# A change to a kernel

A Trainium2 kernel in Tile. Each change is traced through the code before it is run; then its result is given, and at the end why.

## The inputs

From the reference program:

~~~python
kernel_name = 'mk_adj_resnorm_d4_adj_256_cd95d4'
~~~

The reference program's inputs, by name, type and shape:

~~~text
x: float32 [128, 64, 256]
adj: float32 [64, 64]
L0_gnn_W: float32 [256, 256]
L0_gnn_a: float32 [512, 1]
L1_gnn_W_lin: float32 [256, 256]
L1_gnn_W_val: float32 [256, 256]
L1_gnn_a: float32 [4, 64]
L1_gnn_W_out: float32 [256, 256]
L1_gnn_src: int32 [512]
L1_gnn_dst: int32 [512]
L2_gnn_W1: float32 [512, 256]
L2_gnn_b1: float32 [512]
L2_gnn_g1: float32 [512]
L2_gnn_be1: float32 [512]
L2_gnn_W2: float32 [256, 512]
L2_gnn_b2: float32 [256]
L2_gnn_g2: float32 [256]
L2_gnn_be2: float32 [256]
L3_gnn_Wg0: float32 [256, 256]
L3_gnn_bg0: float32 [256]
L3_gnn_Wg1: float32 [256, 256]
L3_gnn_bg1: float32 [256]
L3_gnn_Wih: float32 [4, 1024, 256]
L3_gnn_Whh: float32 [4, 1024, 256]
L3_gnn_bih: float32 [4, 1024]
L3_gnn_bhh: float32 [4, 1024]
~~~

## The kernel

This version passes the check below. Parts that the changes do not touch are left out, as marked.

~~~python
from contextlib import ExitStack
import concourse.bass as bass
import concourse.tile as tile
from concourse import mybir
from concourse.masks import make_identity
from concourse._compat import with_exitstack
F32 = mybir.dt.float32
F32R = mybir.dt.float32r
I32 = mybir.dt.int32
AF = mybir.ActivationFunctionType
OP = mybir.AluOpType
AX = mybir.AxisListType
# ... lines 13 to 16 left out
N = 64
# ... lines 18 to 20 left out
E = 512
EC = E // P
DH = 512
NQ = 16
PQ = 4
QT = 512
GQ = 8
BPS = 2
SROWS = BPS * GQ * HEADS
# ... lines 30 to 36 left out
def kernel_body(ctx: ExitStack, tc: tile.TileContext, i, out):
    nc = tc.nc
    const = ctx.enter_context(tc.tile_pool(name="const", bufs=1))
    small = ctx.enter_context(tc.tile_pool(name="small", bufs=4))
# ... lines 41 to 44 left out
    z_dram = [dram.tile([P, 2 * QT], F32, name=f"z_dram{q}") for q in range(NQ)]
    x3_dram = dram.tile([NB, N, D], F32, name="x3_dram")
    x2_dram = [dram.tile([P, PQ * D], F32, name=f"x2_dram{q}") for q in range(NQ)]
# ... lines 48 to 64 left out
    def rsqrt(dst, var, n):
        nc.vector.tensor_scalar_add(dst, var, LN_EPS)
        nc.gpsimd.tensor_tensor(dst, dst, mhalf[:, :n], OP.pow)
    def layernorm(dst, src, n, engine):
        st = small.tile([P, n, 6], F32, name="ln_st", bufs=5)
        mv = small.tile([P, n, 2], F32, name="ln_mv", bufs=5)
        both = small.tile([P, 2, n], F32, name="ln_rs", bufs=5)
        rs, ng = both[:, 0, :], both[:, 1, :]
        for r in range(n):
            nc.vector.bn_stats(st[:, r, :], src[:, r, :])
            nc.vector.bn_aggr(mv[:, r, :], st[:, r, :])
        rsqrt(rs, mv[:, :, 1], n)
        nc.vector.tensor_scalar_mul(ng, mv[:, :, 0], -1.0)
# ... lines 78 to 84 left out
    def given(do, *args, **more):
        traced = nc.cur_bb.bb.instructions
        first = len(traced)
        with ExitStack() as order:
            for e in latest.values():
                order.enter_context(tc.issue_after(e))
            r = do(*args, **more)
        for t in traced[first:]:
            if t.engine in (mybir.EngineType.PE, mybir.EngineType.DVE, mybir.EngineType.Activation,
                            mybir.EngineType.Pool):
                latest[t.engine] = t
        return r
    x_view = i["x"].rearrange("(q c p) d -> q p c d", c=PQ, p=P)
    with ExitStack() as two:
        A1 = two.enter_context(tc.tile_pool(name="main1", bufs=1)).tile([P, NQ - NA, 2 * QT], F32, name="A1")
# ... lines 100 to 103 left out
        vp = values.enter_context(tc.tile_pool(name="vp", bufs=1, side="right"))
# ... lines 105 to 120 left out
        class su:
            free = (NQ - NA) * 2 * QT
            @classmethod
            def tile(cls, shape, dtype, name):
# ... lines 125 to 132 left out
                elif len(shape) == 4:
# ... lines 134 to 181 left out
        def l0_a(q):
            L0[q] = {"x": xin.pop(q)}
# ... lines 184 to 224 left out
        def l0_e(q):
# ... lines 226 to 236 left out
            L0.pop(q)
            if q + 2 < NQ:
# ... lines 239 to 243 left out
        def l1_qv(q, c2):
# ... lines 245 to 247 left out
            for c in (2 * c2, 2 * c2 + 1):
# ... lines 249 to 257 left out
                for s in range(2):
# ... lines 259 to 261 left out
                    nc.scalar.activation(sp[r, s, c % 2, 0, q % BPS, c // 2, :], pq[r, D:], AF.Copy, scale=SLOPE)
# ... lines 263 to 265 left out
        def reduce_heads(four):
            q, b, _ = four[0]
            S = q // BPS
            if q % BPS == 0 and b == 0:
                pes[S] = bank([E], name="e", bufs=1)
            for k in range(KD):
                for q, b, u in reversed(four):
                    n, r0 = b % 2 * 2 + b // 2 % 2, (q % BPS * 2 + b // 4) * HEADS
                    nc.tensor.matmul(pes[S][n * CG:(n + 1) * CG, :],
# ... lines 275 to 285 left out
        def l1_softmax(S):
            pe = pes.pop(S)
            nc.tensor.matmul(pe, spads[S % 2], gath, start=False, stop=True)
# ... lines 289 to 296 left out
            sm[S] = e, up, dn
        def l1_sums(S):
            e, up, dn = sm[S]
            nc.vector.tensor_tensor_scan(up, keep, e, 0.0, OP.mult, OP.add)
            nc.vector.tensor_tensor_scan(dn[:, ::-1], seg[:, 1:][:, ::-1], up[:, ::-1], NEG, OP.add, OP.max)
        def l1_weights(S):
            e, up, dn = sm.pop(S)
            rows = []
            for row in (e, dn):
                p_ = bank([EC, P])
                for c in range(EC):
                    nc.tensor.transpose(p_[:, c, :], row[:, c * P:(c + 1) * P], ident)
                rows.append(p_)
            at = vp.tile([P, EC, SROWS], F32, name="at")
            rd = vp.tile([P, EC, SROWS], F32, name="rd")
            rd = rd.rearrange("p c (g r) -> p c g r", g=4)
            used = [t.rearrange("p c (g x r) -> p c x g r", g=4, x=2)[:, :, 0] for t in rows]
            nc.vector.reciprocal(rd, used[1])
            for c in range(EC):
                nc.vector.scalar_tensor_tensor(at[:, c, :].rearrange("p (g r) -> p g r", g=4), used[0][:, c],
                                               count[:, c:c + 1], rd[:, c], op0=OP.mult, op1=OP.mult)
            for c in range(EC):
                nc.gpsimd.indirect_dma_start(
                    out=table[S % 2][:, :], out_offset=bass.IndirectOffsetOnAxis(ap=place[:, c:c + 1], axis=0),
                    in_=at[:, c, :], in_offset=None)
            ld[S] = vp.tile([P, N, SROWS // 2], F32, name="ld")
            for s in range(2):
                half = table[S % 2][:PAIRS, :].rearrange("(d n) (s r) -> s d n r", n=N, s=2)[s]
                nc.sync.dma_start(ld[S][s * N:(s + 1) * N], half)
        def v_a(q):
            S, b = divmod(q, BPS)
            v = L1[q]["v"]
            am = vp.tile([P, PQ * HEADS, N], F32, name="am")
            nc.gpsimd.tensor_copy(am.rearrange("p (e r) n -> p e r n", e=2),
                                  ld[S].rearrange("p n (e b r) -> p b e r n", e=2, b=BPS)[:, b])
# ... lines 332 to 356 left out
        def v_c(q, one=True):
            x2 = L1.pop(q)["x2"]
            if one:
                both = bank([2, E], name="z", bufs=2)
                p_ = [both[:, s, :].rearrange("p (k c n) -> p k c n", k=KD, c=PQ) for s in range(2)]
# ... lines 362 to 371 left out
            if one:
                nc.scalar.activation(dst, both.rearrange("p s (b n) -> p s b n", n=N), AF.Copy)
# ... lines 374 to 393 left out
        ends = su.tile([P, 2, E], F32, name="ends")
# ... lines 395 to 421 left out
        def setup_ends():
            for n in range(2):
# ... lines 424 to 426 left out
                nc.vector.tensor_copy(ends[:, n, :], pe_)
# ... lines 428 to 433 left out
        def setup_gather():
            nc.vector.tensor_scalar(ohT, ends, node, None, op0=OP.is_equal)
# ... lines 436 to 444 left out
        def setup_signs():
            below = su.tile([P, KD], F32, name="below")
            nc.vector.tensor_scalar(below, acol, 0.0, None, op0=OP.is_lt)
            nc.vector.scalar_tensor_tensor(acol, acol, 0.0, below, op0=OP.is_gt, op1=OP.subtract)
# ... lines 449 to 485 left out
        def setup_segments():
            nc.vector.memset(seg, 0.0)
            nc.vector.tensor_tensor(seg[:, 1:E], ends[:, 0, 1:], ends[:, 0, :E - 1], OP.not_equal)
            nc.vector.tensor_scalar(keep, seg[:, :E], -1.0, 1.0, op0=OP.mult, op1=OP.add)
            nc.vector.tensor_scalar_mul(seg[:, 1:E], seg[:, 1:E], NEG)
        def setup_pairs():
            nc.vector.scalar_tensor_tensor(pair_r, ends[:, 1, :], float(N), ends[:, 0, :], op0=OP.mult, op1=OP.add)
# ... lines 493 to 528 left out
            nc.tensor.matmul(pd[:, 0:1], an, ones[:, 0:1], start=True, stop=True)
            nc.vector.tensor_add(deg[:, 2:3], deg[:, 0:1], pd[:, 0:1])
            nc.vector.tensor_sub(deg[:, 2:3], deg[:, 2:3], deg[:, 1:2])
            nc.gpsimd.tensor_tensor(deg[:, 3:4], deg[:, 2:3], mhalf[:, 0:1], OP.pow)
            dd = su.tile([P, P], F32, name="dd")
            nc.vector.tensor_scalar_mul(dd, ident, deg[:, 3:4])
            ph_ = bank([P])
            nc.tensor.matmul(ph_, an, dd, start=True, stop=True)
            nc.vector.tensor_scalar_mul(aht, ph_, deg[:, 3:4])
            pt = bank([P])
            nc.tensor.transpose(pt, bd, ident)
            nc.vector.tensor_copy(bdT, pt)
        setup = [setup_zero, setup_segments, setup_bias, setup_pairs]
        setup += [lambda c=c: setup_count(c) for c in range(EC)]
        setup += [setup_place, setup_adjacency]
        LAG = BPS + 1
        queue = []
        def step(do, n, *more):
            if not 0 <= n < NQ:
                return
            traced = nc.cur_bb.bb.instructions
            first = len(traced)
            if queue:
                with tc.issue_after(queue[-1]):
                    do(n, *more)
            else:
                do(n, *more)
            mine = [t for t in traced[first:] if t.engine == mybir.EngineType.PE]
            queue.extend(mine[-1:])
        def sums(q):
            reduce_heads([pend.pop(0) for _ in range(min(4, len(pend)))])
        for q in range(NQ):
            S = q // BPS - 1 if q % BPS == 0 else -1
            between = [
                [(l0_e, q + 1), (l0_a, q + 2)],
                [(sums, q if q else -1), (l1_softmax, S)],
                [(l1_sums, S), (l0_b, q + 2)],
                [(v_b, q - LAG - 1)],
                [(l1_weights, S), (l1_t, q + 1), (l0_c, q + 2)],
                [(sums, q), (l1_qv, q + 1, 0)],
                [(v_c, q - LAG - 1), (v_a, q - LAG)],
                [(l0_d, q + 2), (l1_qv, q + 1, 1)],
            ]
            for b in range(GQ):
                step(l1_graph, q, b)
                for do, n, *more in between[b]:
                    step(do, n, *more)
                if setup:
# ... lines 577 to 584 stand in the diff
        b1, g1, be1 = (vec(n, i[f"L2_gnn_{n}"], M1) for n in ("b1", "g1", "be1"))
        b2, g2, be2 = (vec(n, i[f"L2_gnn_{n}"], M2) for n in ("b2", "g2", "be2"))
        LAST = 4
        Z = [wb.tile([P, 2, QT], F32, name=f"Z{q}") for q in range(NQ - LAST)]
        st1 = wb.tile([P, M1, NQ, 6], F32, name="st1")
# ... lines 590 to 600 stand in the diff
        def hidden(q, m):
            return Z[q][:, m, :] if m < 2 else Aq(q)[:, (m - 2) * QT:(m - 1) * QT]
        ps_a = two.enter_context(tc.tile_pool(name="ps_a", bufs=5, space=PSUM, reuse_waits="tile"))
        pools = [ps_a] * 5
        banks = iter(range(10 ** 6))
        def pbank():
            return pools[next(banks) % len(pools)].tile([P, QT], F32, name="pz")
        def up(q, m):
            p_ = pbank()
            for k in range(KD):
                nc.tensor.matmul(p_, w1[:, k, m * P:(m + 1) * P], Aq(q)[:, k * QT:(k + 1) * QT],
                                 start=k == 0, stop=k == KD - 1)
            return p_
        def put(q, m, p_):
            nc.scalar.activation(hidden(q, m), p_, AF.Identity, bias=b1[:, m:m + 1])
            nc.vector.bn_stats(st1[:, m, q, :], hidden(q, m))
        def up_block(q):
            for m in range(2):
                put(q, m, up(q, m))
                if m == 0:
                    last_tail()
            pz = [up(q, m) for m in (2, 3)]
            for m in (2, 3):
                put(q, m, pz[m - 2])
        SW = [wb.tile([P, 4, 2, P], F32, name="SW0")]
        def weight_sums(S, a11, a12, a21, a22):
            for dst, a, b, op in ((2, a11, a21, OP.subtract), (0, a21, a22, OP.add),
                                  (1, 0, a11, OP.subtract), (3, a12, 1, OP.subtract)):
                a, b = (S[:, x] if isinstance(x, int) else x for x in (a, b))
                nc.gpsimd.tensor_tensor(S[:, dst], a, b, op)
        w1v = w1.rearrange("p k (g m c) -> p k g m c", g=2, m=2)
        w2v = w2.rearrange("p (g k) (m c) -> p g k m c", g=2, m=2)
        weight_sums(SW[0], *(w1v[:, k, :, m, :] for m in range(2) for k in range(2)))
        flat = lambda t: t.rearrange("p k c -> p (k c)")[:, :QT]
        rooms = [[gath, lb, keep], [flat(wv), seg[:, :QT], flat(w0)]]
        rooms_at = iter(range(10 ** 6))
        kept = [wb.tile([P, QT], F32, name=f"kept{n}") for n in range(4)] + [flat(wq)]
        jobs = iter(range(10 ** 6))
        def factor(j, a, S, b, T):
            if j == 1:
                return a(0, 0), b(0, 0)
            if j == 2:
                return a(0, 1), b(1, 0)
            if j == 3:
                return S[3], b(1, 1)
            if j == 4:
                return a(1, 1), T[3]
            return S[j - 5], T[j - 5]
        class Seven:
            def __init__(self, terms, bias, dst, stats, done=None, shape=lambda t: t, order=lambda do, *args: do(*args)):
                self.terms, self.bias, self.dst, self.stats, self.done = terms, bias, dst, stats, done
                self.shape, self.order = shape, order
                self.bank, self.kept = {}, {}
                n = next(jobs) % 2
                self.place = {1: kept[n], 6: kept[2], 5: kept[3], 7: kept[4]}
            def product(self, j):
                self.order(self.multiply, j)
                self.order(self.use, j, self.bank[self.at(j)])
            @staticmethod
            def at(j):
                return {1: 0, 2: 0, 6: 1, 7: 1, 4: 1, 5: 2, 3: 2}[j]
            def multiply(self, j):
                at = self.at(j)
                first = at not in self.bank
                if first:
                    self.bank[at] = pbank()
                for n, term in enumerate(self.terms):
                    lhs, rhs = factor(j, *term)
                    nc.tensor.matmul(self.bank[at], lhs, rhs, start=first and n == 0, stop=n == len(self.terms) - 1,
                                     skip_group_check=True)
            def keep(self, j):
                self.kept[j] = self.place[j]
                return self.kept[j]
            def use(self, j, p_):
                k, dst, shape = self.kept, self.dst, self.shape
                if j == 1:
                    nc.scalar.activation(self.keep(1), p_, AF.Copy)
                elif j == 6:
                    nc.vector.tensor_add(self.keep(6), p_, k[1])
                elif j == 5:
                    nc.scalar.activation(self.keep(5), p_, AF.Identity, bias=self.bias(1))
                elif j == 2:
                    nc.scalar.activation(dst(0, 0), shape(p_), AF.Identity, bias=self.bias(0))
                elif j == 3:
                    if len(self.terms) == 1:
                        nc.scalar.activation(dst(0, 1), shape(p_), AF.Identity, bias=self.bias(0))
                        nc.gpsimd.tensor_tensor(dst(0, 1), dst(0, 1), shape(k[6]), OP.add)
                    else:
                        nc.vector.scalar_tensor_tensor(dst(0, 1), shape(p_), self.bias(0), shape(k[6]),
                                                       op0=OP.add, op1=OP.add)
                elif j == 7:
                    nc.vector.tensor_add(self.keep(7), p_, k[1])
                    nc.gpsimd.tensor_tensor(dst(1, 1), shape(k[7]), shape(k[5]), OP.add)
                else:
                    nc.vector.scalar_tensor_tensor(dst(1, 0), shape(p_), self.bias(1), shape(k[1]),
                                                   op0=OP.add, op1=OP.add)
            def counted(self, m, n):
                self.order(self.stats, m, n)
            def tail(self):
                self.product(4)
                yield self.counted(1, 1)
# ... lines 702 to 708 stand in the diff
            next(feed, None)
            job.product(6)
            if len(job.terms) > 1:
                next(rest, None)
            next(feed, None)
            job.product(5)
            next(rest, None)
            next(feed, None)
            job.product(2)
            for _ in rest:
                pass
# ... lines 720 to 728 stand in the diff
            for job in late:
                for _ in job.tail():
                    pass
            late.clear()
# ... lines 733 to 742 stand in the diff
            t1 = b(0, 1)
            given(nc.gpsimd.tensor_tensor, t3, b(1, 1), t1, OP.subtract)
            yield
            given(nc.vector.tensor_sub, t1, t1, b(0, 0))
            given(nc.gpsimd.tensor_tensor, t2, b(1, 1), t1, OP.subtract)
            given(nc.gpsimd.tensor_tensor, t4, b(1, 0), t2, OP.subtract)
# ... lines 749 to 760 stand in the diff
        def pair(q, g):
            return lambda: up_job(q, g, T[q])
        fill = [one(n) for n in range(7)] + [pair(n, g) for n in (7, 9) for g in range(2)]
        sums_at = {4: 7, 6: 9}
        for n, (do, q) in enumerate([(v_b, NQ - LAG - 1), (v_c, NQ - LAG - 1)] + [
                (do, q) for q in range(NQ - LAG, NQ) for do in (v_a, v_b, v_c)]):
            do(q, *[False] * (do == v_c))
            fill[n]()
            if n in sums_at:
                T[sums_at[n]] = tile_sums(inputs(sums_at[n]))
        q = NQ - LAST - 1
        values.close()
        ps_b = two.enter_context(tc.tile_pool(name="ps_b", bufs=3, space=PSUM, side="right", reuse_waits="tile"))
        pools += [ps_b] * 3
        wc = two.enter_context(tc.tile_pool(name="wc", bufs=1, reuse_waits="tile"))
        Z += [wc.tile([P, 2, QT], F32, name=f"Z{q}") for q in range(NQ - LAST, NQ)]
        SW.append(wc.tile([P, 4, 2, P], F32, name="SW1"))
        weight_sums(SW[1], *(w2v[:, :, k, m, :] for m in range(2) for k in range(2)))
        wd = ctx.enter_context(tc.tile_pool(name="wd", bufs=1, side="right", reuse_waits="tile"))
        wg = [weights(wd, f"wg{n}", i[f"L3_gnn_Wg{n}"]) for n in range(2)]
        bg0 = vec("bg0", i["L3_gnn_bg0"], KD)
        bg1 = bcast(wd, "bg1", i["L3_gnn_bg1"])
        wih1 = wd.tile([P, KD, 3 * D], F32, name="wih1")
        v1 = i["WihT"][0].rearrange("(k p) c -> p k c", p=P)
        nc.sync.dma_start(wih1[:, :, :D], v1[:, :, :D])
        nc.sync.dma_start(wih1[:, :, D:], v1[:, :, 2 * D:])
        bias = wd.tile([P, SKIP, 8], F32, name="bias")
        bias2 = wd.tile([P, SKIP, 8], F32, name="bias2")
        nc.sync.dma_start(bias, i["L3_gnn_bih"].rearrange("s (m p) -> p s m", p=P))
        nc.sync.dma_start(bias2, i["L3_gnn_bhh"].rearrange("s (m p) -> p s m", p=P))
        wx = ctx.enter_context(tc.tile_pool(name="wx", bufs=4, side="right", reuse_waits="tile"))
        def load_x2(q):
            tiles = []
            for a in range(2):
                tiles.append(wx.tile([P, 2, D], F32, name="x2r"))
                nc.sync.dma_start(tiles[a].rearrange("p c d -> p (c d)"), x2_dram[q][:, a * 2 * D:(a + 1) * 2 * D])
            return tiles
        early = {n: load_x2(n) for n in range(2)}
        assert q == NQ - LAST - 1
        ends = range(NQ - LAST, NQ, 2)
        T = {ends[0]: tile_sums(inputs(ends[0]))}
# ... lines 802 to 814 stand in the diff
        def result(q, m):
            return Aq(q).rearrange("p (n m t) -> p n m t", n=PQ, m=M2)[:, :, m, :]
        def parts(t):
            return t.rearrange("p (n t) -> p n t", n=PQ)
        def leave(q, m, p_):
            nc.vector.tensor_scalar_add(result(q, m), parts(p_), b2[:, m:m + 1])
            if q >= NA and m == M2 - 1:
                nc.sync.dma_start(z_dram[q], Aq(q))
        def with_bias(m, q0, q1):
            means = st2[:, m, q0:q1, :].rearrange("p q (h s) -> p (q h) s", h=2)[:, :, 1]
            nc.vector.tensor_scalar_add(means, means, b2[:, m:m + 1])
        pz = {}
        def first(k, feed):
            for q in range(LAST):
                for m in range(M2):
                    if k == 0:
                        pz[q, m] = pbank()
                    given(down, q, m, pz[q, m], [k])
                    if k == M1 - 1:
                        given(nc.vector.bn_stats, st2[:, m, q, :], pz[q, m])
# ... lines 835 to 864 stand in the diff
                for n in range(2):
                    nc.sync.dma_start(z_dram[q + n], Aq(q + n))
            seven(Seven(terms[q], lambda m: b2[:, m:m + 1], lambda m, n: result(q + n, m), stats, done, parts, given),
                  feed)
            for _ in feed:
# ... lines 870 to 877 stand in the diff
            for q in range(LAST):
                if k == 0:
                    given(relu, q, 1)
                if k == 1:
                    given(relu, q, 2)
                    given(relu, q, 3)
# ... lines 884 to 889 stand in the diff
                        a = lambda m, i, g=k // 2: w2[:, 2 * g + i, m * P:(m + 1) * P]
                        T = sums_in_order(b)
                        next(T)
                    else:
                        terms.setdefault(q0, []).append((a, [SW[1][:, n, k // 2] for n in range(4)], b, next(T)))
                yield
        for k in range(M1):
            if k == 1:
                for _ in rest:
                    pass
            feed = beside(k)
            first(k, feed)
# ... lines 902 to 908 stand in the diff
        for m in range(M2):
            for q in ends:
                pz[q, m] = pbank()
                for k in range(M1):
                    given(down, q, m, pz[q, m], [k])
                    if m == 0:
                        next(rest, None)
                given(nc.vector.bn_stats, st2[:, m, q, :], pz[q, m])
                if m and q == ends[0]:
                    for n in range(M2):
                        given(leave, q, n, pz[q, n])
            given(with_bias, m, NQ - 2, NQ)
            given(normalisation, sc2, sh2, st2, g2, be2, m)
        for m in range(M2):
            given(nc.scalar.activation, result(q, m), parts(pz[q, m]), AF.Identity, bias=b2[:, m:m + 1])
        nc.sync.dma_start(z_dram[q], Aq(q))
        nc.vector.tensor_add(bias, bias, bias2)
    we = ctx.enter_context(tc.tile_pool(name="we", bufs=1, reuse_waits="tile"))
    work = ctx.enter_context(tc.tile_pool(name="work3", bufs=2, reuse_waits="tile"))
    late = ctx.enter_context(tc.tile_pool(name="late", bufs=2, reuse_waits="tile"))
    ps = ctx.enter_context(tc.tile_pool(name="ps3", bufs=1, space=PSUM, reuse_waits="tile"))
    out_view = out.rearrange("(b t) d -> b t d", t=N)
    GB = 16
    ST = 5
    NG = NB // GB
    NP = NG // 2
    assert GB * N == 2 * QT
    def gbank(shape):
        return ps.tile([P] + shape, F32, name="g", bufs=2)
    def lbank(shape):
        return ps.tile([P] + shape, F32, name="l", bufs=6)
    class Weights:
        ready = {}
        def __init__(self, p):
            self.p = p
        def load(self):
            x = we.tile([P, 8, 2 * D], F32, name="wx", bufs=2)
            h = we.tile([P, 7, 2 * D], F32, name="wh", bufs=2)
            self.tiles = x, h
            raw = [t[:, :4].rearrange("p k c -> p (k c)").rearrange("p (k c) -> p k c", k=KD) for t in (x, h)]
            if self.p in self.ready:
                for t, d in zip(self.tiles, self.ready[self.p]):
                    nc.sync.dma_start(t, d)
            else:
                for t, w in zip(raw, (i["WihT"], i["WhhT"])):
                    nc.sync.dma_start(t, w[self.p - 1].rearrange("(k p) c -> p k c", p=P))
            self.raw = [t.rearrange("p k (g m c) -> p k g m c", g=4, m=2) for t in raw]
            sums = [[t[:, j].rearrange("p (g c) -> p g c", g=4) for j in range(4, t.shape[1])] for t in (x, h)]
            self.S = [sums[0], [self.raw[1][:, 0, :, 1]] + sums[1]]
        def sums(self, n):
            a11, a12, a21, a22 = (self.raw[n][:, k, :, m] for k, m in ((0, 0), (1, 0), (0, 1), (1, 1)))
            S1, S2, S3, S4 = self.S[n]
            add, sub = OP.add, OP.subtract
# ... lines 962 to 966 left out
            self.ready.setdefault(self.p, []).append(d)
    def prepare(w):
        first = w.p not in w.ready
        w.load()
        yield
        if first:
            for n in range(2):
                w.sums(n)
                yield
    rb = work.tile([P, KD, P], F32, name="rb", bufs=1)
    ones = work.tile([P, P], F32, name="st", bufs=ST)
# ... lines 978 to 985 left out
    def turned(src):
        t = work.tile([P, 4, 4, 32], F32, name="st", bufs=ST)
        nc.vector.transpose(t, src.rearrange("p n (j t) -> p j n t", t=32))
        o = work.tile([P, 4, 4, 32], F32, name="st", bufs=ST)
# ... lines 990 to 1005 left out
    def gcn(g, half, bank, name):
        q = g * 2 + half
        here = A0[:, q % NA, :]
        x2r = early.pop(q, None) or load_x2(q)
        zs = [here[:, a * QT:(a + 1) * QT].rearrange("p (c m t) -> p c m t", c=2, m=KD) for a in range(2)]
        def scale(a):
            z = zs[a]
            for m in range(KD):
                nc.scalar.activation(z[:, :, m, :], z[:, :, m, :], AF.Identity,
                                     bias=sh2[:, m:m + 1], scale=sc2[:, m:m + 1])
        if q >= NA:
            nc.sync.dma_start(here, z_dram[q])
        else:
            for a in range(2):
                scale(a)
        yield
        def fetch(a):
            z = zs[a]
            if q >= NA:
                scale(a)
# ... lines 1026 to 1040 left out
        if q >= NA:
            came = []
            for a in range(2):
                came.append(fetch(a))
                yield
            for a in range(2):
                norm(a, came[a])
                yield
        else:
            for a in range(2):
                norm(a, fetch(a))
                yield
        x3 = here.rearrange("p (c d) -> p c d", c=PQ)
        p_ = neighbours(bank, lambda c, f: x3[:, c, f:f + 64])
        own = work if name == "hT" else late
        hT = own.tile([P, KD, QT], F32, name=name, bufs=2)
        dst = hT.rearrange("p k (c s n) -> p s (k c) n", c=PQ, s=2)
        nc.vector.tensor_copy(dst[:, 0], p_[0].rearrange("p k c n -> p (k c) n"))
        nc.scalar.activation(dst[:, 1], p_[1].rearrange("p k c n -> p (k c) n"), AF.Copy)
        yield
        hN = own.tile([P, KD, QT], F32, name=name, bufs=2)
        for m in range(KD):
# ... lines 1063 to 1069 left out
            yield
        ys = []
        for a in range(2):
# ... lines 1073 to 1078 left out
            y = work.tile([P, 2, D], F32, name="st", bufs=ST)
            nc.vector.tensor_add(y, p_, bg1[:, None, :].to_broadcast([P, 2, D]))
            ys.append(y)
            yield
# ... lines 1083 to 1085 left out
        dst = Hs[g // 2][:, g % 2].rearrange("p k t (h c s) -> p h s k c t", h=2, s=2)[:, half]
        nc.vector.tensor_scalar_max(dst[:, 0], p_[0], 0.0)
        nc.scalar.activation(dst[:, 1], p_[1], AF.Relu)
        yield
    def gate_of(n):
        return "ifgo".index(n), AF.Tanh if n == "g" else AF.Sigmoid
    def lstm(pair):
        H = Hs[pair]
        unit = 0
        for n in range(2):
            for w0 in range(0, N, QT // GB):
                Hw = H[:, n, :, w0:w0 + QT // GB, :]
                ends = []
                def gates(j):
                    i_, g_ = (late.tile([P, QT // GB, GB], F32, name="gate", bufs=6) for _ in range(2))
                    o = late.tile([P, QT // GB, GB], F32, name=("hid", "hs")[j], bufs=1)
# ... lines 1102 to 1112 left out
                    ends.append((o, g_))
                    if j == KD - 1:
                        for jj, (o, t) in enumerate(ends):
                            nc.vector.tensor_mul(Hw[:, jj], o, t)
                for j in range(KD):
                    given(gates, j)
                    yield "at", unit
                    unit += 1
        for p in range(2, SKIP + 1):
# ... lines 1122 to 1124 left out
            cell = late.tile([P, 2, 2, nw, GB], F32, name="cell", bufs=1)
            hid = late.tile([P, 2, 2, nw, GB], F32, name="hid", bufs=1)
            hsums = late.tile([P, 4, nw, GB], F32, name="hs", bufs=1)
# ... lines 1128 to 1131 left out
            def rows():
                return [late.tile([P, 2, nw, GB], F32, name="gate", bufs=6) for m in range(2)]
            def sums_of(dst, b11, b12, b21, b22, fast, slow, between=None):
                fast.tensor_tensor(dst[:, 0], b12, b11, OP.subtract)
                fast.tensor_tensor(dst[:, 1], b22, dst[:, 0], OP.subtract)
                if between:
                    between()
                slow.tensor_tensor(dst[:, 2], b22, b12, OP.subtract)
                slow.tensor_tensor(dst[:, 3], b21, dst[:, 1], OP.subtract)
            def input_sums(r, s):
                if s < p:
                    t = xsums[r, s] = late.tile([P, 4, nw, GB], F32, name="xs", bufs=2)
# ... lines 1144 to 1150 left out
            def output(r, s, m, o, t, groups):
                last = s == p - 1
                if last and p == SKIP:
                    for n in groups:
                        if (pair * 2 + n) not in lasts:
                            lasts[pair * 2 + n] = late.tile([P, 2, KD, P], F32, name="hd", bufs=3)
# ... lines 1157 to 1159 left out
                dst = inp(r, s, m) if last else hid[:, m]
# ... lines 1161 to 1168 left out
            def finish(n, r, s, tiles, m):
                c, t = cell[:, m], tiles[n][m]
                if n == "f":
                    nc.gpsimd.tensor_tensor(c, t, c, OP.mult)
                elif n == "i":
                    if s:
                        nc.vector.tensor_mul(t, t, tiles["g"][m])
                        nc.vector.tensor_add(c, c, t)
                    else:
                        nc.vector.tensor_mul(c, t, tiles["g"][m])
                elif n == "o":
                    output(r, s, m, tiles["o"], tiles["g"], (0, 1))
# ... lines 1181 to 1183 left out
            def plain(n, r, tiles):
                t = tiles[n] = rows()
                at, _ = gate_of(n)
                for m in (1, 0):
# ... lines 1188 to 1190 left out
                    for g in range(2):
                        one = banks[:, g] if joint else lbank([nw, GB])
                        for k in range(KD):
                            nc.tensor.matmul(one, w.raw[0][:, k, at, m, :], inp(r, 0, k)[:, g],
                                             start=k == 0, stop=k == KD - 1)
                        if not joint:
                            nc.scalar.activation(t[m][:, g], one, f, bias=b)
                    if joint:
                        nc.scalar.activation(t[m], banks, f, bias=b)
                for m in (1, 0):
                    finish(n, r, 0, tiles, m)
                    tanh(n, tiles, m)
            class Gate:
# ... lines 1204 to 1208 left out
                def part(self, j, src):
                    if not src:
                        if j in self.banks:
                            return
                        self.banks[j] = lbank([nw, GB])
                    r, s = self.r, self.s
                    a, S = w.raw[src], w.S[src]
                    lhs = {1: a[:, 0, self.at, 0], 2: a[:, 1, self.at, 0], 4: a[:, 1, self.at, 1]}.get(j)
                    if lhs is None:
                        lhs = S[{3: 3, 5: 0, 6: 1, 7: 2}[j]][:, self.at]
                    if j <= 3:
                        m, n = ((0, 0), (1, 0), (1, 1))[j - 1]
                        rhs = hid[:, m, n] if src else inp(r, s, m)[:, n]
                    else:
                        rhs = (hsums if src else xsums[r, s])[:, (3, 0, 1, 2)[j - 4]]
                    nc.tensor.matmul(self.banks[j], lhs, rhs, start=src == 0, stop=src == 1)
                def keep(self, j):
                    self.kept[j] = late.tile([P, nw, GB], F32, name="kept", bufs=5)
                    return self.kept[j]
                def product(self, j):
                    for src in range(2):
                        given(self.part, j, src)
                    given(self.use, j)
                def use(self, j):
# ... lines 1233 to 1235 left out
                    elif j == 2:
                        nc.vector.tensor_add(t[0][:, 0], b, k[1])
                    elif j == 6:
                        nc.vector.tensor_add(t[0][:, 1], b, k[1])
                    elif j == 7:
# ... lines 1241 to 1244 left out
                    elif j == 4:
# ... lines 1246 to 1252 left out
                def after(self, m):
                    given(finish, self.n, self.r, self.s, self.tiles, m)
# ... lines 1255 to 1257 left out
            for r in range(len(runs)):
                if p > 2:
                    yield "gap", unit
                for s in range(p):
                    last = s == p - 1
                    if s == 0:
                        tiles = {}
                        for at, n in enumerate("gio"):
# ... lines 1266 to 1270 left out
                            if at < 2:
                                yield "at", unit
                                unit += 1
                    else:
                        names = "fgio"
                        for at, n in enumerate(names):
# ... lines 1277 to 1298 left out
                            elif at < 3:
                                G.product(4)
                                G.product(3)
                            if at < 3:
                                yield "at", unit
# ... lines 1304 to 1310 left out
                        if p == SKIP and last:
# ... lines 1312 to 1314 left out
                        if p < SKIP or not last:
                            given(output, r, s, 0, o.tiles["o"], o.tiles["g"], (0,))
                    if not last:
                        tiles = {}
                        nxt = Gate("f", r, s + 1, tiles)
                        for j in (1, 5, 6, 7, 3, 2):
                            given(nxt.part, j, 0)
                    elif p < SKIP:
                        yield "wait", unit + 1
                    if s:
                        if p < SKIP or not last:
                            given(output, r, s, 1, o.tiles["o"], o.tiles["g"], (1,))
                        given(output, r, s, 0, o.tiles["o"], o.tiles["g"], (1,))
                        if p == SKIP and last:
                            given(output, r, s, 0, o.tiles["o"], o.tiles["g"], (0,))
                        given(hidden_sums, s, lambda: output(r, s, 1, o.tiles["o"], o.tiles["g"], (0,)))
                    else:
                        given(hidden_sums, s, lambda: None)
                    yield "at", unit
                    unit += 1
                    if not last:
                        yield "gap", unit
    def final(g, s, pieces=1):
        if s == SKIP - 1:
            h = lasts.pop(g)
        else:
            h = late.tile([P, 2, KD, P], F32, name="hd", bufs=3)
            for c in range(2):
                nc.gpsimd.tensor_copy(h[:, c].rearrange("p k (w b) -> p k w b", b=GB),
                                      Hs[g // 2][:, g % 2].rearrange("p k (c w s) b -> p c k w s b",
                                                                     c=2, s=SKIP)[:, c, :, :, s, :])
        rows = [v[g * GB:(g + 1) * GB].rearrange("b (c w s) d -> s c w b d", c=2, s=SKIP)[s]
                for v in (x3_dram, out_view)]
        xr = work.tile([P, 2, D], F32, name="x3r")
        for c in range(2):
            nc.sync.dma_start(xr[:, c, :], rows[0][c])
        for cs in ([(0, 1)] if pieces == 1 else [(0,), (1,)]):
            r = slice(cs[0], cs[-1] + 1)
            if pieces == 1:
                ht = turned(h.rearrange("p c m t -> p (c m) t"))
                yield
                xv = xr.rearrange("p c (m i f) -> p c m i f", m=KD, f=32)
                nc.vector.tensor_add(xv, ht, xv)
            else:
                ht = gbank([2, D])
                for c in cs:
                    for k in range(KD):
                        nc.tensor.transpose(ht[:, c, k * P:(k + 1) * P], h[:, c, k], ident)
                nc.vector.tensor_add(xr[:, r], ht[:, r], xr[:, r])
            o = work.tile([P, 2, D], F32, name="st", bufs=ST)
            layernorm(o[:, r], xr[:, r], len(cs), nc.gpsimd)
            for c in cs:
                nc.sync.dma_start(rows[1][c], o[:, c, :])
        yield
# ... lines 1369 to 1375 stand in the diff
    side = {}
    def put(pair, part, *keys):
        for key in keys:
            kind, u = key if isinstance(key, tuple) else ("at", key)
            side.setdefault((pair, kind, u), []).append(part)
    for n, u in [(2, 0), (3, 0), (2, 1), (2, 1), (3, 1), (3, 1), (2, 2), (2, 2), (3, 2), (3, 2), (2, 2), (3, 2)]:
        put(0, parts[n], u)
    put(0, first[0], 3, 4)
    put(0, first[1], 9, 11)
    def gap(u):
        return "gap", u
    def wait(u):
        return "wait", u
    for k in range(NP):
        if k:
            put(k, prepare(weights_of[k, 3]), 0)
            put(k, prepare(weights_of[k, 4]), 23)
        else:
            put(k, prepare(weights_of[k, 4]), 23, 26, 30)
        for n in range(2):
            g = k * 2 + n
            for s in range(SKIP - 1):
                u = 34 + 4 * s + 2 * n
                put(k, final(g, s), u, u + 2)
            if k < NP - 1:
                put(k + 1, final(g, SKIP - 1), n, n + 2)
        if k < NP - 1:
            put(k, prepare(weights_of[k + 1, 2]), 34)
            for n, keys in enumerate([
                    [0, 2, 3, 5, 6, 9, gap(11), 12, wait(15), 16, gap(18)],
                    [2, 5, 6, 8, 9, 19, wait(22), gap(22), gap(25), 26, gap(29)],
                    [6, 8, 9, 12, 13, 27, wait(33), gap(33), gap(36), 37, 38],
                    [9, 11, 12, 15, 16, 34, gap(40), 41, gap(44), 45, 46]]):
                put(k, gcn((k + 1) * 2 + n // 2, n % 2, gbank, "hT"), *keys)
    for k in range(NP):
        for kind, u in lstm(k):
            for part in side.pop((k, kind, u), []):
                given(next, part)
    assert not side, side.keys()
    for n in (1, 0):
        for _ in final((NP - 1) * 2 + n, SKIP - 1, pieces=2):
            pass
_AS_IS = ["adj", "L0_gnn_W", "L1_gnn_a", "L1_gnn_src", "L1_gnn_dst", "L2_gnn_b1", "L2_gnn_g1", "L2_gnn_be1",
          "L2_gnn_b2", "L2_gnn_g2", "L2_gnn_be2", "L3_gnn_Wg0", "L3_gnn_bg0", "L3_gnn_Wg1", "L3_gnn_bg1",
          "L3_gnn_bih", "L3_gnn_bhh"]
def _laid_out(inputs):
    import numpy as np
    a = {n: np.asarray(inputs[n]) for n in inputs}
# ... lines 1424 to 1426 left out
    o["W_linT"] = a["L1_gnn_W_lin"].T
    o["W_valT"] = a["L1_gnn_W_val"].T
    o["W_outT"] = a["L1_gnn_W_out"].T
    o["W1T"] = a["L2_gnn_W1"].T
    o["W2T"] = a["L2_gnn_W2"].T
# ... lines 1432 to 1448 left out
~~~

## The check

Each version is built for the chip and then run in the instruction-level simulator with its race detector on. The run must end, and the outputs must be finite and agree with the reference within bounds. A version can fail by a data race, a semaphore race, a deadlock, NaN or inf, wrong values, a read of memory that it has not written, or a refusal by the build. The simulator fills memory that was never written with NaN and refuses most reads of bytes that still belong to an earlier tile. Tile gives a tile its slot at its first write; tiles of one tag take their slots in the order in which the code first writes them, while other ready work may be reordered; a deadlock over slots is found when the kernel is built.

## Change 1, to the kernel above

~~~diff
--- before.py
+++ after.py
@@ -577,8 +577,9 @@
                     setup.pop(0)()
         sums(q)
         S = NQ // BPS - 1
-        for do in (l1_softmax, l1_sums, l1_weights):
-            do(S)
+        given(l1_softmax, S)
+        given(l1_sums, S)
+        l1_weights(S)
         ph.close()
         wb = two.enter_context(tc.tile_pool(name="wb", bufs=1, reuse_waits="tile"))
         M1, M2 = DH // P, D // P
@@ -590,11 +591,17 @@
         st2 = wb.tile([P, M2, NQ, 6], F32, name="st2")
         sc1, sh1 = (wb.tile([P, M1], F32, name=n) for n in ("sc1", "sh1"))
         sc2, sh2 = (const.tile([P, M2], F32, name=n) for n in ("sc2", "sh2"))
-        def normalisation(scale, shift, st, gamma, beta, m):
+        def normalisation(*args):
+            for part in halves(*args):
+                part()
+        def halves(scale, shift, st, gamma, beta, m):
             mv = wb.tile([P, 2], F32, name="bn_mv", bufs=4)
             c = slice(m, m + 1)
+            return [lambda: variance(mv, scale[:, c], st, m), lambda: affine(mv, scale, shift, gamma, beta, c)]
+        def variance(mv, dst, st, m):
             nc.vector.bn_aggr(mv, st[:, m, :, :].rearrange("p q s -> p (q s)"))
-            rsqrt(scale[:, c], mv[:, 1:2], 1)
+            rsqrt(dst, mv[:, 1:2], 1)
+        def affine(mv, scale, shift, gamma, beta, c):
             nc.vector.tensor_mul(scale[:, c], scale[:, c], gamma[:, c])
             nc.vector.tensor_mul(shift[:, c], mv[:, 0:1], scale[:, c])
             nc.vector.tensor_sub(shift[:, c], beta[:, c], shift[:, c])
@@ -702,7 +709,11 @@
                 yield self.counted(1, 0)
                 if self.done:
                     self.order(self.done)
-        late = []
+        late, aside = [], []
+        def two_aside():
+            for part in aside[:2]:
+                given(part)
+            del aside[:2]
         def seven(job, feed=iter(())):
             rest = late.pop(0).tail() if late else iter(())
             job.product(1)
@@ -720,9 +731,11 @@
             next(feed, None)
             job.product(3)
             job.counted(0, 0)
+            two_aside()
             next(feed, None)
             job.product(7)
             job.counted(0, 1)
+            two_aside()
             next(feed, None)
             late.append(job)
         def last_tail():
@@ -733,10 +746,10 @@
         def tile_sums(b):
             t2, t3, t4 = rooms[next(rooms_at) % len(rooms)]
             t1 = b(0, 1)
-            nc.gpsimd.tensor_tensor(t3, b(1, 1), t1, OP.subtract)
-            nc.vector.tensor_sub(t1, t1, b(0, 0))
-            nc.gpsimd.tensor_tensor(t2, b(1, 1), t1, OP.subtract)
-            nc.gpsimd.tensor_tensor(t4, b(1, 0), t2, OP.subtract)
+            given(nc.gpsimd.tensor_tensor, t3, b(1, 1), t1, OP.subtract)
+            given(nc.vector.tensor_sub, t1, t1, b(0, 0))
+            given(nc.gpsimd.tensor_tensor, t2, b(1, 1), t1, OP.subtract)
+            given(nc.gpsimd.tensor_tensor, t4, b(1, 0), t2, OP.subtract)
             return [t1, t2, t3, t4]
         def sums_in_order(b):
             t2, t3, t4 = rooms[next(rooms_at) % len(rooms)]
@@ -749,12 +762,12 @@
             yield [t1, t2, t3, t4]
         def inputs(q):
             return lambda k, n: Aq(q + n)[:, k * QT:(k + 1) * QT]
-        def up_job(q, g, T, done=None, **more):
+        def up_job(q, g, T, done=None, feed=iter(()), **more):
             a = lambda m, k: w1[:, k, (2 * g + m) * P:(2 * g + m + 1) * P]
             dst = lambda m, n: hidden(q + n, 2 * g + m)
             stats = lambda m, n: nc.vector.bn_stats(st1[:, 2 * g + m, q + n, :], dst(m, n))
             seven(Seven([(a, [SW[0][:, n, g] for n in range(4)], inputs(q), T)],
-                        lambda m: b1[:, 2 * g + m:2 * g + m + 1], dst, stats, done, **more))
+                        lambda m: b1[:, 2 * g + m:2 * g + m + 1], dst, stats, done, **more), feed)
         T = {}
         def one(q):
             return lambda: up_block(q)
@@ -802,13 +815,23 @@
         given(up_block, q)
         T[ends[1]] = tile_sums(inputs(ends[1]))
         def finish(g):
-            return lambda: [normalisation(sc1, sh1, st1, g1, be1, 2 * g + m) for m in range(2)]
-        for g in range(2):
-            for q in ends:
-                up_job(q, g, T[q], finish(g) if q == ends[-1] else None, order=given)
+            def done():
+                both = [halves(sc1, sh1, st1, g1, be1, 2 * g + m) for m in range(2)]
+                aside.extend(h[n] for n in range(2) for h in both)
+            return done
         def relu(q, m):
             h = hidden(q, m)
             nc.scalar.activation(h, h, AF.Relu, bias=sh1[:, m:m + 1], scale=sc1[:, m:m + 1])
+        def early_relus():
+            yield
+            for q in range(LAST):
+                yield
+                given(relu, q, 0)
+        for g in range(2):
+            for q in ends:
+                last = q == ends[-1]
+                up_job(q, g, T[q], finish(g) if last else None, feed=early_relus() if last and g else iter(()),
+                       order=given)
         def down(q, m, p_, ks):
             for k in ks:
                 nc.tensor.matmul(p_, w2[:, k, m * P:(m + 1) * P], hidden(q, k), start=k == 0, stop=k == M1 - 1)
@@ -835,30 +858,32 @@
                         if m:
                             for n in range(M2):
                                 given(leave, q, n, pz[q, n])
-                    elif k == 0 and m == 0 and q in (0, 1):
+                    elif k == 0 and m == 0 and q < 3:
                         next(rest, None)
                 next(feed, None)
         terms = {}
         def prepare(q):
             terms[q] = []
+            later = [(k, n) for k in range(M1) for n in range(2)]
+            def one():
+                k, n = later.pop(0)
+                given(relu, q + 2 + n, k)
             for g in range(2):
-                for k in range(2):
-                    for n in range(2):
-                        given(relu, q + n, 2 * g + k)
-                    if k == 0:
-                        yield
                 b = lambda k, n, g=g: hidden(q + n, 2 * g + k)
                 a = lambda m, k, g=g: w2[:, 2 * g + k, m * P:(m + 1) * P]
                 T = sums_in_order(b)
-                yield next(T)
+                next(T)
+                one()
+                yield
                 terms[q].append((a, [SW[1][:, n, g] for n in range(4)], b, next(T)))
+                one()
                 if g == 0:
-                    yield
-        def ready(q):
-            for k in range(M1):
-                for n in range(2):
-                    given(relu, q + n, k)
+                    one()
                 yield
+            one()
+            yield
+            one()
+            one()
         def down_job(q, feed):
             stats = lambda m, n: nc.vector.bn_stats(st2[:, m, q + n, :], result(q + n, m))
             def done():
@@ -870,8 +895,6 @@
                 pass
         rooms += [[Z[n // 2][:, n % 2] for n in range(3 * g, 3 * g + 3)] for g in range(2)]
         rest = late.pop(0).tail()
-        for q in range(LAST):
-            given(relu, q, 0)
         def beside(k):
             q0 = LAST
             early = [(q0 + n, j) for j in (2 * (k // 2), 2 * (k // 2) + 1) for n in range(2)]
@@ -884,6 +907,9 @@
                 else:
                     if k < 3:
                         given(relu, *early[q])
+                if k >= 2:
+                    given(relu, q0 + 2 + q % 2, 2 * (k - 2) + q // 2)
+                two_aside()
                 if k % 2 and q in (0, 1):
                     if q == 0:
                         b = lambda i, n, g=k // 2: hidden(q0 + n, 2 * g + i)
@@ -902,7 +928,7 @@
         for m in range(M2):
             given(with_bias, m, 0, LAST)
         for q in range(LAST, NQ - 2, 2):
-            down_job(q, prepare(q + 2) if q + 2 < NQ - 2 else ready(q + 2))
+            down_job(q, prepare(q + 2) if q + 2 < NQ - 2 else iter(()))
         ends = range(NQ - 2, NQ)
         rest = late.pop(0).tail()
         pz = {}
@@ -1369,7 +1395,7 @@
     weights_of = {(k, p): Weights(p) for k in range(NP) for p in range(2, SKIP + 1)}
     parts = [gcn(n // 2, n % 2, gbank if n % 2 == 0 else lbank, "hT" if n % 2 == 0 else "xs") for n in range(4)]
     first = [prepare(weights_of[0, p]) for p in (2, 3)]
-    for n in [0, 0, 0, 1, 0, 1, 0, 1, 0, 1, 0, 1, 2, 0, 1, 0, 1, 3, 1, 2, 2, 1, 3, 3]:
+    for n in [0, 0, 0, 1, 1, 0, 1, 0, 0, 1, 0, 0, 1, 1, 0, 2, 1, 3, 1, 1, 2, 2, 3, 3]:
         given(next, parts[n])
     for part in first:
         next(part)
~~~

### Trace

**1. Hunks in order.**
- a: `l1_softmax` and `l1_sums` go through `given`; `l1_weights` stays plain.
- b: `normalisation` is split into `variance` and `affine`, reached through `halves`; tag `bn_mv`, bufs=4.
- c: a list `aside` and `two_aside`, called twice in `seven`.
- d: `tile_sums` instructions go through `given`.
- e: `up_job` gains `feed`.
- f: `finish(g)` queues four parts; `early_relus` replaces the block of `relu(q, 0)`.
- g: `rest` is advanced for q < 3; `prepare` is rewritten; `ready` is removed.
- h: `beside` gains relus for tiles 6 and 7, plus `two_aside`.
- i: the last feed is `iter(())`.
- j: the order of `parts` steps changes.

**2. Added ordering (a, d).** `given` enters `tc.issue_after(e)` for the latest instruction of each engine. Those instructions were traced earlier, so every new edge points backwards in program order. Data edges and first writes of one tag follow that order too. Can a cycle arise? Not from these edges alone. At the first call `latest` may be empty, and then the loop enters no context. The operands in `tile_sums` are unchanged.

**3. Closures and arguments (b, f).** `halves` binds `mv, scale, st, m, c` per call, so the comprehension over m does not share a late value. The queue is `h[n] for n in range(2) for h in both`: variance m0, variance m1, affine m0, affine m1. Each pair taken by `two_aside` keeps variance ahead of affine. Two `bn_mv` tiles per group fit in four slots. `finish(g)` receives g as a parameter. `normalisation(*args)` runs both parts in order for sc2 too.

**4. Group 0 constants against their first reader.** Job (14, g=0) is appended to `late`. Job (12, g=1) takes its tail, and `for _ in rest` after product 2 runs it to the end. The tail counts (1,1), then (1,0), then calls done, so `aside` holds four parts. After product 3, `two_aside` issues both variances; after product 7, both affines. Columns 0 and 1 of sc1/sh1 are written before job (14, g=1) begins. All st1 entries for m=0,1 precede done: (0,0) and (0,1) come in the job's own `seven`, the others in its tail.

**5. Does `early_relus` finish?** `seven` has six `next(feed, None)` calls: after products 1, 6, 5, 2, 3 and 7. The generator yields once at the top and once in the loop before relu 0. Call 1: nothing. Call 2: nothing. Call 3: relu(0,0). Call 4: relu(1,0). Call 5: relu(2,0). Call 6: relu(3,0), then the end. Exactly four relus are issued, though `up_job` drains nothing afterwards. `down(0, ..., [0])` follows them.

**6. Group 1 constants.** `rest` is the tail of (14, g=1). In `first(0)`, q=0 runs product 4 and count (1,1); q=1 runs count (1,0); q=2 runs done. That is why the bound moved to q < 3. The feed step of q=2 then issues two variances and that of q=3 two affines. The first relu with m=2 is in `beside(1)`. The relus of `beside(0)` are (q,1) and early (4,0),(5,0),(4,1),(5,1), which need only columns 0 and 1. This closes.

PSUM demand: the eight `pz` tiles of `first(0)` still surround a product 4 issued at q=0, and the added `next` touches no bank.

**7. Relu coverage, each tile exactly once.**
- Tiles 0–3: m=0 in step 5, m=1 at k=0, m=2,3 at k=1.
- Tiles 4, 5: k=0 gives m=0,1; k=2 gives m=2,3.
- Tiles 6, 7: `relu(q0 + 2 + q % 2, 2 * (k - 2) + q // 2)`. For k=2: (6,0),(7,0),(6,1),(7,1). For k=3: (6,2),(7,2),(6,3),(7,3).
- `later` has eight entries. `one()` is called three times for g=0, twice for g=1, then 1 + 2: eight in all, with no pop from an empty list.
- `prepare(6)` covers 8, 9; `prepare(8)` covers 10, 11; `prepare(10)` covers 12, 13; `prepare(12)` covers 14, 15.

`down_job` drains its feed, so the removed `ready(14)` is replaced in full and `iter(())` in `down_job(12)` owes nothing.

**8. Do the sums now overwrite a room that a late job still reads?** `prepare` used to spend its first step on relus; now it calls `next(T)` there. Rooms: four earlier `tile_sums` calls used indices 0–3. The `beside` sums take 4 and 5, rooms 0 and 1 of four; `prepare(6)` takes rooms 2 and 3; `prepare(8)` takes 0 and 1 again. During `down_job(6, prepare(8))`, job 4 still owes product 4, which reads `T[3]`, t4 of rooms 0 and 1. Feed call 1 comes after product 1, before any `next(rest)`.

What does the first stage write? `given(nc.gpsimd.tensor_tensor, t3, b(1, 1), t1, OP.subtract)` and then `yield`: only t3. Product 7 is the reader of `T[2]`=t3, and job 4 issued it inside its own `seven`. The second stage writes t1, t2 and t4 at feed call 2. Before that call stands `if len(job.terms) > 1: next(rest, None)`, and down jobs have two terms, so product 4 has read both t4 tiles. Room 1 is touched from call 3 on. `prepare(10)` repeats the pattern on rooms 2 and 3 against job 6. The order holds.

**9. In-place t1.** `t1 = b(0, 1)` is changed in place, so its relu must come first. For `prepare(6)` it is in `beside`; for later ones it is in the previous, drained feed. The relus inside a step concern q+2 and q+3, other tiles. Dependencies in program order give the reference value.

**10. Step order of parts (j).** Counts in the new list: nine 0s, nine 1s, three 2s, three 3s, as before; the later `put` adds six each for 2 and 3, and the generator has nine yields when q < NA. Part 0 holds its two y tiles (tag `st`, five slots) from list positions 11–12 to 15, with only part 1's hN steps between. Part 1 holds its two from 17 and 19 to 20, with only part 3's first step between. `x2r` has four slots: `load_x2(2)` at position 16 follows part 0's norms (2, 3), and `load_x2(3)` at 18 follows part 1's (5, 7). Parts 0 and 1 use separate bank and hT/xs tags. Some lines of `gcn` are left out; nothing printed crosses a slot limit.

**11. Operands.** GpSimd works only on SBUF tiles in the new paths, agreeing with the Trainium skill's PSUM page that it cannot touch PSUM. No new tile or shape appears, so no space sum is needed.

**12. Weighing.** No fault was found. The riskiest new access is the t3 write in the first step of `prepare(8)` while job 4 is still open. It is closed by the `yield` directly after that write in `sums_in_order`, together with `next(rest, None)` before feed call 2. What remains is slot pressure in the reordered `gcn` steps. The forecast is that the version passes.

Verdict before the run: it passes the check (chance of passing: 89 in 100).

### Result

The version passed the check. It also gave the right result on a Trainium2 chip.

## Why change 1 passed

A near version read memory that it had not written, or went out of bounds:

~~~text
RuntimeError: Attempt to read data for sbuf tensor sh1_5312 (id: 592) accessed memory that's potentially conflicting with
  - u_5148 (line 282, id: 561)
~~~

From that version to this one:

~~~diff
--- before.py
+++ after.py
@@ -711,7 +711,8 @@
                     self.order(self.done)
         late, aside = [], []
-        def one_aside():
-            if aside:
-                given(aside.pop(0))
+        def two_aside():
+            for part in aside[:2]:
+                given(part)
+            del aside[:2]
         def seven(job, feed=iter(())):
             rest = late.pop(0).tail() if late else iter(())
@@ -731,9 +732,9 @@
             job.product(3)
             job.counted(0, 0)
-            one_aside()
+            two_aside()
             next(feed, None)
             job.product(7)
             job.counted(0, 1)
-            one_aside()
+            two_aside()
             next(feed, None)
             late.append(job)
@@ -816,6 +817,6 @@
         def finish(g):
             def done():
-                for m in range(2):
-                    aside.extend(halves(sc1, sh1, st1, g1, be1, 2 * g + m))
+                both = [halves(sc1, sh1, st1, g1, be1, 2 * g + m) for m in range(2)]
+                aside.extend(h[n] for n in range(2) for h in both)
             return done
         def relu(q, m):
@@ -858,5 +859,5 @@
                             for n in range(M2):
                                 given(leave, q, n, pz[q, n])
-                    elif k == 0 and m == 0 and q in (0, 1):
+                    elif k == 0 and m == 0 and q < 3:
                         next(rest, None)
                 next(feed, None)
@@ -909,5 +910,5 @@
                 if k >= 2:
                     given(relu, q0 + 2 + q % 2, 2 * (k - 2) + q // 2)
-                one_aside()
+                two_aside()
                 if k % 2 and q in (0, 1):
                     if q == 0:
~~~

The tightest place is column 2 of `sc1`/`sh1`, first read by `given(relu, q, 2)` at q=0 in `beside(1)`. Those columns are produced by four queued parts that `done` appends only on the third `next(rest, None)`. The bound `q < 3` supplies that third call in `first(0)` at q=2. The `two_aside()` of `beside(0)` then issues both variances at q=2 and both affines at q=3. Columns 2 and 3 are complete before k=1.

The near version advanced `rest` only for `q in (0, 1)`. Its `done` ran in the drain at k == 1, just before `beside(1)`. That generator traces `relu(0, 2)` and `relu(0, 3)` ahead of its first `one_aside()`, so `bias=sh1[:, m:m + 1]` had no writer. The bytes still belonged to an earlier tile, as the message says of `sh1_5312` and `u_5148`. The message does not name the instruction; `relu(0, 2)` is the likely one.

The wider bound alone would not do: with one part per step, only column 2 would be ready, and `relu(0, 3)` would still come first (not run). That most reads of another tile's bytes are refused comes from the check, and the message shows one refused; that a read waits only for writers traced before it is inferred from the near run.

The trace in hindsight. The forecast was right. Step 6 decided it: it places `done` at q=2, the variances at q=2 and the affines at q=3, and finds the first m=2 reader in `beside(1)`. Step 8 says "Room 1 is touched from call 3 on." At feed call 3, `prepare` enters g=1 and runs `next(T)`, which writes t3 of room 1; its t1, t2 and t4 wait for call 4. This is harmless, since product 7 of job 4, the reader of that t3, is already issued. Step 12 ranks the t3 write as riskiest, while the near run shows the `sh1` order to be the fragile one. Step 10 rested partly on left-out `gcn` lines; the pass settles its slot doubt for the build and simulator.

To carry over. When a computation is split into parts drained from a queue by generator steps, count the `next` calls up to the part that fills the queue and the drains after it, and place both before the first reader of each column.
